# A change to a kernel

A Trainium2 kernel in raw Bass. Each change is traced through the code before it is run; then its result is given, and at the end why.

## The inputs

From the reference program:

~~~python
kernel_name = 'mk_prb_d1_jaxref_r8_047af4'
~~~

The reference program's inputs, by name, type and shape:

~~~text
L0_attn_x: float32 [2, 1024, 128]
L0_attn_qkv_w: float32 [384, 128]
L0_attn_qkv_b: float32 [384]
L0_attn_out_w: float32 [128, 128]
L0_attn_out_b: float32 [128]
L0_ffn_ew: float32 [6, 3]
L0_ffn_act_w: float32 [6]
L0_ffn_We: float32 [20, 128, 128]
L0_ffn_be: float32 [20, 128]
L0_ffn_Wq: float32 [6, 128, 128]
L0_ffn_Wk: float32 [6, 128, 128]
L0_ffn_Wv: float32 [6, 128, 128]
L0_ffn_Wo: float32 [6, 128, 128]
L0_ffn_ln_g: float32 [128]
L0_ffn_ln_b: float32 [128]
~~~

## The kernel

This version passes the check below. Parts that the changes do not touch are left out, as marked.

~~~python
import concourse.bass as bass
from concourse import mybir
from contextlib import ExitStack
F32 = mybir.dt.float32
BF16 = mybir.dt.bfloat16
ACT = mybir.ActivationFunctionType
ALU = mybir.AluOpType
AX = mybir.AxisListType
D = 128
NB, S = 2, 1024
T = NB * S
TT = T // 128
TB = S // 128
CH = 512
NCH = S // CH
HA, DA = 16, 8
HB, DB = 8, 16
NODES, PREV = 6, 5
UP = 8
RING = 4
STAGES = 4
# ... lines 22 to 24 left out
GQ = 256
# ... lines 26 to 32 left out
def edges():
    first, out = 0, []
    for c in range(NODES):
        n = min(c + 1, PREV)
        out.append(((first + n - 1, first, first + n // 2), (c, c - n + 1, c - n + 1 + n // 2)))
        first += n
    return out
KEY_TILES = {"A": [[0], [1, 7], [2, 6], [3, 5], [4]], "B": [[j] for j in range(TB)]}
N_TILES = {kind: len(KEY_TILES[kind]) for kind in "AB"}
N_PROBS = {"A": 5, "B": 4}
MT_SLOT = {"A": 1, "B": 3}
def key_tiles(kind, i):
    out, at = [], 0
    for j in KEY_TILES[kind][i]:
        q0 = 128 * j if kind == "A" else 0
        out.append((j, at, q0))
        at += S - q0
    return out
def query_tiles(kind, i):
    if kind == "B":
        return [(i, 0, S)]
    return [(TB - 1 - j, at, at + S - q0) for j, at, q0 in key_tiles(kind, i)]
def width(kind, i):
    return query_tiles(kind, i)[-1][2]
def pieces(kind, i):
    return [(lo, min(lo + CH, width(kind, i))) for lo in range(0, width(kind, i), CH)]
def last_tile(kind, g):
    return [j for tiles in KEY_TILES[kind] for j in tiles if kind == "B" or 128 * j < GQ * (g + 1)][-1]
N_PIECES = {k: sum(len(pieces(k, j)) for j in range(N_TILES[k])) for k in "AB"}
NODE_AT = {(4, 1): ("node", 0), (4, 5): ("node", 1)}
PREP_AT = {(4, 7): ("q", 0), (5, 1): ("q", 1), (5, 5): ("k", 0), (5, 7): ("k", 1),
           (6, 1): ("v", 0), (6, 5): ("v", 1)}
PREP_A_AT = {(4, 3): ("q", 0), (5, 0): ("q", 1), (5, 3): ("k", 0), (6, 0): ("k", 1),
# ... lines 66 to 73 stand in the diff
TIMES = {"A0": 1, "AL": NB * HA // UP - 2, "AZ": 1, "B0": 1, "BL": (NODES - 1) * NB, "BE": 1, "T": 1}
EXTRA = {"A0": START_AT, "AL": {}, "AZ": PREP_A_AT, "B0": PREP_AT, "BL": {**NODE_AT, **PREP_AT},
         "BE": {**XA_AT, **FIN_AT}, "T": {}}
PREPARES = ("AZ", "B0", "BL")
STEPS = {k: 3 if k == "T" else UP for k in KINDS}
TURNS = {k: N_TILES["A"] if k[0] == "A" else TB for k in KINDS}
def which_turns(kind):
    return "A" if kind[0] == "A" else "B"
def kind_at(kind, k, lag):
    if k - lag >= 0:
        return None if kind == "T" else kind[0]
    return {"A0": None, "AL": "A", "AZ": "A", "B0": "A", "BL": "B", "BE": "B", "T": "B"}[kind]
class Count:
    def __init__(self, **per):
        self.per = {k: per.get(k, 0) for k in KINDS}
    def before(self, kind, r):
        n = sum(self.per[x] * TIMES[x] for x in KINDS[:KINDS.index(kind)])
        return n + r * self.per[kind] if TIMES[kind] > 1 and self.per[kind] else n
    def after(self, kind, r):
        return self.before(kind, r) + self.per[kind]
# ... lines 94 to 101 left out
PREPS = Count(AZ=1, B0=1, BL=1)
# ... lines 103 to 107 left out
N_CONST = 10 + 2 * RING
# ... lines 109 to 112 left out
def piece_no(kind, k, j):
    which = kind_at(kind, k, 2)
# ... lines 115 to 118 left out
def dual_attention_kernel(nc, x, w_qk, w_va, w_oa, b_a, out_b, cos, sin, ew, act_w, we_t, we_q,
                          be, wq, wk, wv, wo, ln_g, ln_b, out):
    ctx = ExitStack()
    with ctx:
# ... lines 123 to 128 left out
        qk_dram = {"A": nc.dram_tensor("dram_qk_a", (2, 6, NB * HA * DA, S), BF16).ap(),
                   "B": nc.dram_tensor("dram_qk_b", (2, 6, NB * HB * DB, S), BF16).ap()}
        raw_dram = {"A": nc.dram_tensor("dram_raw_a", (NB * HA, 128, GQ), F32).ap(),
                    "B": nc.dram_tensor("dram_raw_b", (NB * HB, 128, GQ), F32).ap()}
        rec_dram = {"A": nc.dram_tensor("dram_rec_a", (NB, HA, S), F32).ap(),
                    "B": nc.dram_tensor("dram_rec_b", (NB, HB, S), F32).ap()}
        srcT = sb("srcT", [128, NODES * T])
        xtok = sb("xtok", [128, TT * D])
# ... lines 137 to 139 left out
        probs = [sb(f"probs{s}", [128, S]) for s in range(N_PROBS["B"])]
        vtok_a = sb("vtok_a", [128, TT * D])
# ... lines 142 to 153 left out
        full = [sb(f"full{s}", [128, CH]) for s in range(STAGES)]
        parts = [sb(f"parts{s}", [128, 3, CH], BF16) for s in range(STAGES)]
# ... lines 156 to 169 left out
        be_sb = sb("be_sb", [128, NODES * 3])
# ... lines 171 to 174 left out
        lnb = sb("lnb", [128, D])
        stats = sb("stats", [128, TT * 6])
        mv = sb("mv", [128, TT * 2])
        rstd = sb("rstd", [128, TT])
        power = sb("power", [128, TT])
        zeros = sb("zeros", [128, CH])
        fin = sb("fin", [128, T])
        raw_w = srcT[:, 2 * T:5 * T]
        we_t_sb = raw_w[:, 0:NODES * 3 * D]
        we_q_sb = raw_w[:, NODES * 3 * D:NODES * 4 * D]
        w4_sb = raw_w[:, NODES * 4 * D:NODES * 8 * D]
        xn = fin
        exps = {"B": probs, "A": probs + [rec_b]}
        s1 = [pb(f"s1_{n}", [128, S]) for n in range(2)]
        s2 = [pb(f"s2_{n}", [128, CH]) for n in range(2)]
# ... lines 190 to 203 stand in the diff
        x_in = [sem(f"x_in{n}") for n in range(NB)]
        qk_in = [sem(f"qk_in{n}") for n in range(RING)]
        mrow_in = [sem(f"mrow_in{n}") for n in range(RING)]
        ctx_out = [sem(f"ctx_out{n}") for n in range(2)]
        written = sem("written")
        a_written = [sem(f"a_written{n}") for n in range(STAGES)]
        half = [s1[n // 2][:, n % 2 * CH:(n % 2 + 1) * CH] for n in range(4)]
        misc_rows = misc[0:3 * TB, 0:64].bitcast(BF16)
        def need(eng, s, value):
            if isinstance(value, int) and value <= 0:
                return
            eng.wait_ge(s, value)
# ... lines 216 to 234 left out
        def _(sp):
            xt = x.rearrange("(t p) d -> p t d", p=128)
            def load_x(h):
                sp.dma_start(xtok[:, h * S:(h + 1) * S].rearrange("p (t d) -> p t d", d=D),
                             xt[:, h * TB:(h + 1) * TB, :]).then_inc(x_in[h], 16)
# ... lines 240 to 248 left out
            sp.dma_start(ewb[:, :], ew.partition_broadcast(128)).then_inc(wb_in, 16)
            sp.dma_start(actb[:, :], act_w.partition_broadcast(128)).then_inc(wb_in, 16)
            sp.dma_start(be_sb[:, :], be).then_inc(wb_in, 16)
            sp.dma_start(we_t_sb, we_t).then_inc(wb_in, 16)
            sp.dma_start(we_q_sb.rearrange("p (n d) -> p n d", n=NODES),
                         we_q.rearrange("n p d -> p n d")).then_inc(wb_in, 16)
            for n, w in enumerate((wq, wk, wv, wo)):
                sp.dma_start(w4_sb[:, n * NODES * D:(n + 1) * NODES * D].rearrange("p (n d) -> p n d", n=NODES),
# ... lines 257 to 273 stand in the diff
                sp.wait_ge(s, 3 * 16)
            def load_unit(kind, r, k, b):
                which = "B" if kind[0] == "B" or (kind, k) == ("AZ", UP) else "A"
                row = 0 if (kind, k) == ("AZ", UP) else head_row(kind, r, k, b)
                dims, slot = (DA, DB)[which == "B"], k % RING
                if k < UP:
                    need(sp, pv_done, added(kind, r, k - RING))
                else:
                    need(sp, written, 4 * 3 * 16 * PREPS.after(kind, r))
                for op, dst in ((0, qs[slot]), (1, ks[slot])):
                    sp.dma_start(dst[0:6 * dims, :],
                                 qk_dram[which][op, :, bass.ds(row * dims, dims), :]
                                 ).then_inc(qk_in[slot], 16)
            sp.wait_ge(dve_const, 3 * RING)
            sp.wait_ge(pool_const, N_CONST)
# ... lines 289 to 291 left out
            def read_contexts(kind, r, b):
                which, heads, width = ("A", HA, DA) if kind == "B0" else ("B", HB, DB)
# ... lines 294 to 303 left out
            def spread_reciprocals(kind, r, b):
                which, heads, width = ("A", HA, DA) if kind == "B0" else ("B", HB, DB)
                cols = heads * S // 128
                sp.wait_ge(rec_ready, NORMS.after(kind, r))
# ... lines 308 to 310 left out
                sp.wait_ge(rec_out, 16 * NORMS.after(kind, r))
                for n, batch in enumerate(norm_batches(kind, b)):
                    dst = table[:, n * S:(n + 1) * S] if which == "A" else rec_b[:, :]
                    src = rec_dram[which][bass.ds(batch, 1), :, :].rearrange("o h n -> (o h) n")
                    sp.dma_start(dst, src.unsqueeze(1).broadcast_to([heads, width, S])).then_inc(rec_in, 16)
            def phase(kind, r, c, b):
                ph = PHASES.before(kind, r)
                for k in range(STEPS[kind]):
# ... lines 319 to 326 left out
                    if NORMS.per[kind] and k == 2:
                        for s in ctx_out:
                            sp.wait_ge(s, 16 * (UP // 2) * ph)
                        sp.wait_ge(prep_ps, PREP_STEPS.before(kind, r))
                        if kind == "T":
                            sp.wait_ge(fin_ps, 2)
                        read_contexts(kind, r, b)
                    if NORMS.per[kind] and k == (2 if kind == "T" else 3):
                        spread_reciprocals(kind, r, b)
                    if kind_at(kind, k, 1):
                        sp.wait_ge(mrow_sb, u)
                        sp.dma_start(qs[(k - 1) % RING][MROW:KALL, :].rearrange("a (i n) -> a i n", n=128),
                                     mrows[(k - 1) % 2][:, :]).then_inc(mrow_in[(k - 1) % RING], 16)
                    if kind == "A0" and 2 <= k < 2 + 2 * NCH:
                        write_a(2 * NCH + k - 2)
                    if kind == "A0" and k == UP - 1:
                        for s in a_written:
                            sp.wait_ge(s, 2 * 3 * 16)
                    if kind in PREPARES and k == 5:
                        need(sp, node_ready, 2 * NODE_PHASES.after(kind, r))
                        need(sp, prep_ps, PREP_STEPS.before(kind, r))
                        sp.dma_start(vsrc[:, :], srcT[:, bass.ds((c + 1) // 2 * T + b * S, S)]
# ... lines 349 to 356 stand in the diff
            for b in range(NB):
                sp.wait_ge(out_ready, b + 1)
                sp.dma_start(out.rearrange("(t p) d -> p t d", p=128)[:, b * TB:(b + 1) * TB, :],
                             fin[:, b * S:(b + 1) * S].rearrange("p (t d) -> p t d", d=D)).then_inc(stored, 16)
            sp.wait_ge(stored, 16 * NB)
            for s in ctx_out:
                sp.wait_ge(s, 16 * UP // 2 * (NB * HA // UP + NODES * NB))
            sp.wait_ge(written, 4 * 3 * 16 * NODES * NB)
            sp.wait_ge(rec_out, 16 * NORMS.after("T", 0))
        @block.gpsimd
        def _(pool):
            pl = nc.gpsimd
            pl.memset(ident[:, :], 0.0).then_inc(pool_const, 1)
            pl.memset(mask_q[:, :], 0.0).then_inc(pool_const, 1)
            pl.memset(mask_k[:, :], 0.0).then_inc(pool_const, 1)
            pool.wait_ge(pool_const, 3)
            pl.affine_select(out=ident[:, :], in_=ident[:, :], pattern=[[-1, 128]], compare_op=ALU.not_equal,
                             fill=1.0, base=0, channel_multiplier=1).then_inc(pool_const, 1)
            pl.memset(power[:, :], -0.5).then_inc(pool_const, 1)
            pool.wait_ge(pool_const, 5)
            pl.tensor_copy(ident_h[:, :], ident[:, :]).then_inc(pool_const, 1)
            for n in range(NB):
                pool.wait_ge(ln_stats, n + 1)
                pl.tensor_tensor(rstd[:, n * TB:(n + 1) * TB], rstd[:, n * TB:(n + 1) * TB],
                                 power[:, n * TB:(n + 1) * TB], ALU.pow).then_inc(ln_pow, 1)
            pl.affine_select(out=mask_q[:, :], in_=mask_q[:, :], pattern=[[-1, 128]], compare_op=ALU.is_ge,
                             fill=MASKED, base=0, channel_multiplier=1).then_inc(pool_const, 1)
            pl.affine_select(out=mask_k[:, :], in_=mask_k[:, :], pattern=[[1, 128]], compare_op=ALU.is_ge,
                             fill=MASKED, base=0, channel_multiplier=-1).then_inc(pool_const, 1)
            pl.memset(ones_row[:, :], 1.0).then_inc(pool_const, 1)
            pl.memset(zeros[:, :], 0.0).then_inc(pool_const, 1)
            pool.wait_ge(dve_const, 3 * RING)
            for s in range(RING):
                pl.memset(vs[s][:, :, LROW:LROW + 1], 1.0).then_inc(pool_const, 1)
            for s in range(RING):
                pool.wait_ge(pool_const, N_CONST - RING + s)
                pl.memset(ks[s][MROW:128, :], 1.0).then_inc(pool_const, 1)
            pool.wait_ge(pool_const, N_CONST)
            def low_part(n):
# ... lines 396 to 403 stand in the diff
                    u = UP * ph + k
                    if kind_at(kind, k, 1):
                        v, nm, mp = u - 1, neg_max[(k - 1) % 2], mparts[(k - 1) % 2]
                        pool.wait_ge(max_done, MAXIMA.before(kind, r) + (steps_before(kind, k, 0) if k else 0))
                        need(pool, mt_ready, v - 1)
                        pl.tensor_tensor(mp[:, 0:TB], nm[:, :], zeros[:, 0:TB], ALU.add).then_inc(max_parts, 1)
                        pool.wait_ge(max_parts, 4 * v + 1)
                        pl.tensor_tensor(mres[:, :], nm[:, :], mp[:, 0:TB], ALU.subtract).then_inc(max_parts, 1)
                        pool.wait_ge(max_parts, 4 * v + 2)
                        pl.tensor_tensor(mp[:, TB:2 * TB], mres[:, :], zeros[:, 0:TB], ALU.add).then_inc(max_parts, 1)
                        pool.wait_ge(max_parts, 4 * v + 3)
                        pl.tensor_tensor(mp[:, 2 * TB:3 * TB], mres[:, :], mp[:, TB:2 * TB],
                                         ALU.subtract).then_inc(max_parts, 1)
                    if kind != "T":
                        which = kind[0]
                        dims = (DA, DB)[which == "B"]
                        batch = {"A0": 0, "AL": r, "AZ": 1, "B0": 0, "BL": b * -1 + 1, "BE": 1}[kind]
                        head = {"AL": (r * -1 + 1) * UP, "AZ": UP}.get(kind, 0) + k
                        need(pool, pv_done, added(kind, r, k - RING))
                        if kind in ("A0", "AL") and k == 0:
                            pool.wait_ge(va_sb, TT // 4 if kind == "AL" else TB // 4)
                        if which == "B":
                            pool.wait_ge(v_ready, NCH * PREPS.before(kind, r))
                        src = (vtok_a, vtok_b)[which == "B"][:, :].rearrange("p (t d) -> p t d", d=D)
# ... lines 428 to 438 stand in the diff
                        pool.wait_ge(bias_used, 2)
                        pl.tensor_copy(cur[:, 0:2 * D], comp[:, 0:2 * D]).then_inc(cur_ready, 1)
                        pl.tensor_copy(cur_bias[:, 0:2], bias_b[:, 0:2]).then_inc(cur_ready, 1)
                    if kind == "BL" and k == 0:
                        pool.wait_ge(mrow_sb, u - 1)
                        pl.tensor_tensor(cur[:, 0:2 * D], comp[:, bass.ds(c * 5 * D, 2 * D)], zeros[:, 0:2 * D],
                                         ALU.add).then_inc(cur_ready, 1)
                        pl.tensor_copy(cur[:, 2 * D:4 * D], comp[:, bass.ds(c * 5 * D - 2 * D, 2 * D)]
                                       ).then_inc(cur_ready, 1)
                        pl.tensor_copy(cur_bias[:, 0:2], bias_b[:, bass.ds(c * 3, 2)]).then_inc(cur_ready, 1)
                        pl.tensor_copy(cur_bias[:, 2:3], bias_b[:, bass.ds(c * 3 - 1, 1)]).then_inc(cur_ready, 1)
                    if NORMS.per[kind] and k == (2 if kind == "T" else 3):
                        pool.wait_ge(rec_in, 16 * NORMS.after(kind, r))
                        pool.wait_ge(ctx_in, 16 * (S // GQ) * NORMS.after(kind, r))
# ... lines 453 to 456 left out
                        else:
                            pl.tensor_tensor(ctx_b[:, :], ctx_b[:, :], rec_b[:, :], ALU.mult).then_inc(ctx_ready, 1)
                    if kind in PREPARES and k in (5, 6):
                        for n in {5: (0, 1), 6: (2, 3)}[k]:
                            g = 4 * PREPS.before(kind, r) + n
                            f, p = full[n % STAGES], parts[n % STAGES]
                            pool.wait_ge(prep_full, g + 1)
                            pl.tensor_tensor(f[:, :], f[:, :], p[:, 0, :], ALU.subtract).then_inc(parts_done, 1)
                            pool.wait_ge(parts_done, 3 * g + 1)
                            pl.tensor_tensor(p[:, 1, :], f[:, :], zeros[:, :], ALU.add).then_inc(parts_done, 1)
                            pool.wait_ge(parts_done, 3 * g + 2)
                            pl.tensor_tensor(p[:, 2, :], f[:, :], p[:, 1, :], ALU.subtract).then_inc(parts_done, 1)
            walk(pool, phase)
            for n in range(NB):
                pool.wait_ge(fin_stats, n + 1)
                pl.tensor_tensor(rstd[:, n * TB:(n + 1) * TB], rstd[:, n * TB:(n + 1) * TB],
                                 power[:, n * TB:(n + 1) * TB], ALU.pow).then_inc(fin_pow, 1)
        @block.scalar
        def _(act):
            def transposed(g):
                act.wait_ge(xt_ps, g + 1)
                nc.scalar.copy(srcT[:, g * CH:(g + 1) * CH], half[g]).then_inc(xt_sb, 1)
            def high_part(n):
                act.wait_ge(rope_full, n + 1)
                need(act, a_written[n % STAGES], 3 * 16 * (n // STAGES))
                nc.scalar.copy(parts[n % STAGES][:, 0, :], full[n % STAGES][:, :]).then_inc(rope_hi, 1)
            def middle_part(n):
                act.wait_ge(rope_res, n + 1)
# ... lines 485 to 491 stand in the diff
                    nc.scalar.activation(comp[:, (5 * n + w) * D:(5 * n + w + 1) * D],
                                         half[n % 4][:, w * D:(w + 1) * D], ACT.Copy,
                                         scale=ewb[:, 3 * n + w:3 * n + w + 1]).then_inc(comp_sb, 1)
            transposed(0)
            transposed(1)
            for n in range(2 * NCH):
                high_part(n)
# ... lines 499 to 510 stand in the diff
                for k in range(STEPS[kind]):
                    u = UP * ph + k
                    for i in range(TURNS[kind]):
                        which = kind_at(kind, k, 2)
                        if which and i < N_TILES[which]:
                            x0 = PIECES.before(kind, r) + piece_no(kind, k, i)
                            scale = (SCALE_A, SCALE_B)[which == "B"]
                            buf = exps[which][i % N_PROBS[which]]
                            need(act, pv_done, added(kind, r, k - 3) + i - N_PROBS[which] + 1)
                            for n, (lo, hi) in enumerate(pieces(which, i)):
# ... lines 521 to 524 left out
                        if i == 0 and kind_at(kind, k, 3):
                            act.wait_ge(pv_done, added(kind, r, k - 3))
                            need(act, ctx_out[(k - 3) % 2], 16 * ((UP // 2) * ph + (k - 3) // 2))
                            nc.scalar.copy(csb[(k - 3) % 2][:, :], cps[:, 0:GQ]).then_inc(ctx_sb, 1)
                        if i == MT_SLOT[which_turns(kind)] + 1 and kind_at(kind, k, 1):
                            act.wait_ge(mt_ready, u)
                            need(act, mrow_in[(k - 3) % RING], 16 * (2 * ph + (k - 3) // RING + 1)
                                 if kind_at(kind, k, 3) else 0)
                            nc.scalar.copy(mrows[(k - 1) % 2][:, :], misc_rows).then_inc(mrow_sb, 1)
                        if kind == "A0" and 1 <= k <= 2 * NCH and i == 2:
                            high_part(2 * NCH + k - 1)
                        if kind == "A0" and 1 <= k <= 2 * NCH and i == 4:
                            middle_part(2 * NCH + k - 1)
                        done = (k, i - 1) if i else (k - 1, TURNS[kind] - 1)
                        if done in EXTRA[kind]:
                            extra(kind, r, c, b, ph, *EXTRA[kind][done])
            def extra(kind, r, c, b, ph, what, w):
                preps = PREPS.before(kind, r)
                steps = PREP_STEPS.before(kind, r) + (prep_no(kind, what, w) if kind in PREPARES else 0)
                if what == "node":
                    act.wait_ge(prep_ps, steps)
                    act.wait_ge(cur_ready, CUR_FIRST + CUR_COPIES.after(kind, r))
                    nc.scalar.activation(srcT[:, bass.ds(c * T + b * S + w * CH, CH)], misc[:, :], ACT.Identity,
                                         bias=cur_bias[:, 2:3]).then_inc(node_ready, 1)
                elif what in ("q", "k"):
                    n = 2 * (what == "k") + w
                    act.wait_ge(prep_ps, steps)
                    act.wait_ge(cur_ready, CUR_FIRST + CUR_COPIES.after(kind, r))
                    need(act, written, 4 * 3 * 16 * preps)
                    bias = cur_bias[:, (what == "k"):(what == "k") + 1]
                    nc.scalar.activation(full[n % STAGES][:, :], misc[:, :], ACT.Identity, bias=bias)
                    nc.scalar.activation(parts[n % STAGES][:, 0, :], misc[:, :], ACT.Identity, bias=bias
                                         ).then_inc(prep_full, 1)
                elif what == "v":
                    act.wait_ge(prep_ps, steps)
                    need(act, vs_ready, UP * ph)
                    nc.scalar.copy(vtok_b[:, bass.ds(b * TB * D + w * CH, CH)], misc[:, :]).then_inc(v_ready, 1)
                elif what == "va":
                    act.wait_ge(va_ps, w + 1)
                    nc.scalar.copy(vtok_a[:, w * CH:(w + 1) * CH], misc[:, :]).then_inc(va_sb, 1)
                elif what == "fin":
                    act.wait_ge(fin_ps, w + 1)
                    nc.scalar.copy(fin[:, w * CH:(w + 1) * CH], misc[:, :]).then_inc(fin_sb, 1)
            walk(act, phase)
            for w in range(2):
                act.wait_ge(fin_ps, 2 + w + 1)
                nc.scalar.copy(fin[:, S + w * CH:S + (w + 1) * CH], misc[:, :]).then_inc(fin_sb, 1)
        @block.vector
        def _(dve):
            ve = nc.vector
            order = [0]
            def after(ins):
                order[0] += 1
                ins.then_inc(dve_order, 1)
                dve.wait_ge(dve_order, order[0])
            def moments(src, t0, tiles):
# ... lines 581 to 583 left out
                for t in range(t0, t0 + tiles):
                    last = ve.bn_aggr(mv[:, 2 * t:2 * t + 2], stats[:, 6 * t:6 * t + 6])
                after(last)
            for s in range(RING):
                for ring in (qs[s][:, :], ks[s][:, :], vs[s][:, :, :]):
                    ve.memset(ring, 0.0).then_inc(dve_const, 1)
            for n in range(NB):
                dve.wait_ge(x_in[n], 16)
                moments(xtok, n * TB, TB)
                ve.tensor_scalar_add(rstd[:, n * TB:(n + 1) * TB], mv[:, 2 * n * TB + 1:2 * (n + 1) * TB:2], EPS_A
                                     ).then_inc(ln_stats, 1)
            for t in range(TT):
                if t % TB == 0:
# ... lines 597 to 606 stand in the diff
                dve.wait_ge(rot_ps, m + 1)
                need(dve, rope_full, n)
                ve.scalar_tensor_tensor(rope[h][:, :], bank[:, :], bias_a[:, 2 * op + h:2 * op + h + 1],
                                        table[:, h * S + w * CH:h * S + (w + 1) * CH], ALU.add, ALU.mult
                                        ).then_inc(rot_done, 1)
                if h:
                    dve.wait_ge(rot_done, m + 1)
                    need(dve, a_low, n - STAGES + 1)
                    ve.tensor_tensor(full[n % STAGES][:, :], rope[0][:, :], rope[1][:, :], ALU.add
                                     ).then_inc(rope_full, 1)
            dve.wait_ge(wa_in, 16 * 6)
# ... lines 618 to 626 stand in the diff
                                 actb[:, n:n + 1], None, ALU.mult)
                last = ve.tensor_scalar(comp[:, (5 * n + 4) * D:(5 * n + 5) * D], we_q_sb[:, n * D:(n + 1) * D],
                                        ewb[:, 3 * n:3 * n + 1], None, ALU.mult)
            last.then_inc(wo_ready, 1)
            def biases(w):
                dve.wait_ge(bias_ps, w + 1)
                if w == 0:
                    ve.tensor_tensor(vbias[:, :], misc[:, 0:3 * NODES], ewb[:, :], ALU.mult).then_inc(bias_used, 1)
                    dve.wait_ge(bias_used, 1)
                    after(ve.tensor_copy(bias_b[:, :], vbias[:, :]))
                    after(ve.tensor_tensor(bias_b[:, 2:3 * NODES:3], be_sb[:, 0:3 * NODES:3], ewb[:, 0:3 * NODES:3],
                                           ALU.mult))
                elif w == 1:
                    ve.tensor_tensor(bias_b[:, 2:3 * NODES:3], misc[:, 0:NODES], bias_b[:, 2:3 * NODES:3],
                                     ALU.add).then_inc(bias_used, 1)
                elif w == 2:
                    ve.tensor_tensor(row_o[:, :], misc[0:1, 0:128], row_o[:, :], ALU.add)
# ... lines 644 to 652 stand in the diff
                    u = UP * ph + k
                    for i in range(TURNS[kind]):
                        if kind != "T":
                            if i == 0:
                                need(dve, max_parts, 4 * (u - 1))
                            n = steps_before(kind, k, 0) + i
                            dve.wait_ge(s1_ready, MAXIMA.before(kind, r) + n + 1)
                            for t, lo, hi in query_tiles(kind[0], i):
                                last = ve.tensor_reduce(neg_max[k % 2][:, t:t + 1], s1[n % 2][:, lo:hi], AX.X,
                                                        ALU.max, negate=True)
                            last.then_inc(max_done, 1)
                        if NORMS.per[kind] and (k, i) == ((2, 7) if kind == "T" else (3, 1)):
                            dve.wait_ge(sums_in, 16 * NORMS.after(kind, r))
                            cols = (HA if kind == "B0" else HB) * S // 128
                            for n in range(NORMS.per[kind]):
                                ve.reciprocal(sums[:, n * cols:(n + 1) * cols], sums[:, n * cols:(n + 1) * cols]
                                              ).then_inc(rec_ready, 1)
                        what, g = EXTRA[kind].get((k, i), ("", 0))
                        if what == "bias":
                            biases(g)
# ... lines 673 to 678 stand in the diff
            def finish(n):
                dve.wait_ge(fin_sb, NCH * (n + 1))
                moments(fin, n * TB, TB)
                ve.tensor_scalar_add(rstd[:, n * TB:(n + 1) * TB], mv[:, 2 * n * TB + 1:2 * (n + 1) * TB:2], EPS_B
                                     ).then_inc(fin_stats, 1)
                dve.wait_ge(fin_pow, n + 1)
                for t in range(n * TB, (n + 1) * TB):
                    last = ve.tensor_scalar(fin[:, t * D:(t + 1) * D], fin[:, t * D:(t + 1) * D], mv[:, 2 * t:2 * t + 1],
                                            rstd[:, t:t + 1], ALU.subtract, ALU.mult)
                after(last)
                f3 = fin[:, n * S:(n + 1) * S].rearrange("p (t d) -> p t d", d=D)
                after(ve.tensor_tensor(f3, f3, lng[:, :].unsqueeze(1).broadcast_to([128, TB, D]), ALU.mult))
                ve.tensor_tensor(fin[:, n * S:(n + 1) * S], fin[:, n * S:(n + 1) * S], xtok[:, n * S:(n + 1) * S],
                                 ALU.add).then_inc(out_ready, 1)
# ... lines 693 to 696 left out
        def _(pe):
# ... lines 698 to 700 left out
            pe.wait_ge(pool_const, 4)
            def transposes(batch):
                for t in range(batch * TB, (batch + 1) * TB):
                    pe.wait_ge(xn_ready, t + 1)
                    last = te.transpose(half[t // 4][:, t % 4 * 128:(t % 4 + 1) * 128], xn[:, t * D:(t + 1) * D],
# ... lines 706 to 708 left out
            def rotate(m, bank):
                chunk, w = m // 4, m % 4
                mm(bank[:, :], w_a[:, w * D:(w + 1) * D], srcT[:, chunk * CH:(chunk + 1) * CH]).then_inc(rot_ps, 1)
            def values_a(g, bank):
                for t in range(4):
                    last = mm(bank[:, t * D:(t + 1) * D], srcT[:, (4 * g + t) * D:(4 * g + t + 1) * D],
# ... lines 715 to 721 stand in the diff
                              w4_sb[:, (w * NODES + n) * D:(w * NODES + n + 1) * D])
                last.then_inc(comp_ps, 1)
            transposes(0)
            pe.wait_ge(wqk_in, 16)
            for m in range(4 * NCH):
                pe.wait_ge(xt_sb, m // 4 + 1)
                need(pe, rot_done, m - 3)
# ... lines 729 to 743 stand in the diff
                        for x in range(3):
                            last = mm(misc[:, 3 * n + x:3 * n + x + 1],
# ... lines 746 to 751 stand in the diff
                                  vbias[:, 3 * n + 2:3 * n + 3])
                elif w == 2:
                    mm(misc[0:1, 0:128], bias_a[:, 4:5], w_a[:, 5 * D:6 * D])
                    last = mm(misc[0:1, 128:256], bias_b[:, 3 * NODES - 1:3 * NODES], ident[:, :])
# ... lines 756 to 761 stand in the diff
                    need(pe, ctx_sb, u)
                    pe.wait_ge(vs_ready, u + 1)
                for j, at, q0 in key_tiles(which, i):
                    for g in range(q0 // GQ, S // GQ):
                        lo, hi = max(g * GQ, q0), (g + 1) * GQ
                        last = te.matmul(cps[g * VW:(g + 1) * VW, lo - g * GQ:GQ], vs[k % RING][:, j, :],
                                         exps[which][i % N_PROBS[which]][:, at + lo - q0:at + hi - q0],
                                         start=(i == 0), stop=(j == last_tile(which, g)),
                                         tile_position=(0, g * VW))
                last.then_inc(pv_done, 1)
            def release(kind, r, what, w):
                preps = PREPS.before(kind, r)
# ... lines 774 to 792 left out
            def extra(kind, r, c, b, what, w):
                cols = slice(w * CH, (w + 1) * CH)
                if what == "node":
                    pe.wait_ge(ctx_ready, NORMS.after(kind, r))
                    pe.wait_ge(cur_ready, CUR_FIRST + CUR_COPIES.after(kind, r))
# ... lines 798 to 800 left out
                elif what in ("q", "k"):
# ... lines 802 to 804 left out
                    pe.wait_ge(cur_ready, CUR_FIRST + CUR_COPIES.after(kind, r))
                    at = (c // PREV if op else c) * T + b * S + w * CH
                    mm(misc[:, :], cur[:, op * D:(op + 1) * D], srcT[:, bass.ds(at, CH)]).then_inc(prep_ps, 1)
                elif what == "v":
                    pe.wait_ge(vsrc_in, 16 * PREPS.after(kind, r))
# ... lines 810 to 815 left out
                elif what == "rot":
                    pe.wait_ge(xt_sb, w // 4 + 1)
# ... lines 818 to 838 left out
            def phase(kind, r, c, b):
                ph = PHASES.before(kind, r)
                for k in range(STEPS[kind]):
                    u = UP * ph + k
                    which = kind_at(kind, k, 2)
                    for i in range(TURNS[kind]):
# ... lines 845 to 863 left out
                        if kind != "T":
# ... lines 865 to 880 left out
                            last.then_inc(s1_ready, 1)
# ... lines 882 to 894 left out
            for w in range(NCH):
                pe.wait_ge(fin_sb, NCH + w)
                last_node(1, w, NORMS.after("T", 0))
def rotation_tables():
    import numpy as np
    half = DA // 2
# ... lines 901 to 906 left out
def kernel(**inputs):
# ... lines 908 to 912 left out
    w, bias = a["attn_qkv_w"], a["attn_qkv_b"]
# ... lines 914 to 939 left out
~~~

## The check

Each version is built for the chip and then run in the instruction-level simulator with its race detector on. The run must end, and the outputs must be finite and agree with the reference within bounds. A version can fail by a data race, a semaphore race, a deadlock, NaN or inf, wrong values, a read of memory that it has not written, or a refusal by the build. The simulator fills memory that was never written with NaN and refuses most reads of bytes that still belong to an earlier tile.

## Change 1, to the kernel above

~~~diff
--- before.py
+++ after.py
@@ -66,8 +66,7 @@
              (6, 3): ("v", 0), (7, 0): ("v", 1)}
 XA_AT = {(1, 1): ("xa", 0), (1, 5): ("xa", 1), (2, 1): ("xa", 2), (2, 5): ("xa", 3)}
 FIN_AT = {(4, 1): ("fin", 0), (4, 5): ("fin", 1)}
-START_AT = {**{(0, i): ("bias", i) for i in range(4)},
-            (0, 4): ("rot", 8), (1, 0): ("rot", 9), (1, 3): ("rot", 10), (2, 0): ("rot", 11),
+START_AT = {(0, 0): ("bias", 1), (0, 1): ("bias", 2), (0, 2): ("bias", 3), (0, 4): ("rot", 8), (1, 0): ("rot", 9), (1, 3): ("rot", 10), (2, 0): ("rot", 11),
             (2, 3): ("rot", 12), (3, 0): ("rot", 13), (3, 3): ("rot", 14), (4, 0): ("rot", 15),
             (4, 3): ("va", 2), (5, 0): ("va", 3)}
 KINDS = ["A0", "AL", "AZ", "B0", "BL", "BE", "T"]
@@ -190,14 +189,14 @@
         cps = pb("cps", [128, CH])
         misc = pb("misc", [128, CH])
         sems = ("wqk_in wa_in wb_in dve_const pool_const ln_stats ln_pow xn_ready xt_ps xt_sb dve_order rot_ps rot_done "
-                "rope_full rope_hi rope_res rope_mid a_low va_ps va_sb comp_ps comp_sb wo_ready bias_ps bias_used "
+                "rope_full rope_hi rope_res rope_mid a_low va_ps va_sb comp_ps comp_sb wo_ready bias_ps bias_used x_ready "
                 "cur_ready s1_ready max_done max_parts "
                 "mt_ready mrow_sb s2_ready exp_done pv_done ctx_sb vs_ready prep_ps prep_full parts_done v_ready "
                 "node_ready vsrc_in sums_in ctx_in rec_ready rec_out rec_in ctx_ready xa_ps xa_done fin_ps fin_sb "
                 "fin_stats fin_pow out_ready stored")
         (wqk_in, wa_in, wb_in, dve_const, pool_const, ln_stats, ln_pow, xn_ready, xt_ps, xt_sb, dve_order, rot_ps, rot_done,
          rope_full, rope_hi, rope_res, rope_mid, a_low, va_ps, va_sb, comp_ps, comp_sb, wo_ready, bias_ps,
-         bias_used, cur_ready, s1_ready, max_done,
+         bias_used, x_ready, cur_ready, s1_ready, max_done,
          max_parts, mt_ready, mrow_sb, s2_ready, exp_done, pv_done, ctx_sb, vs_ready, prep_ps, prep_full,
          parts_done, v_ready, node_ready, vsrc_in, sums_in, ctx_in, rec_ready, rec_out, rec_in, ctx_ready, xa_ps,
          xa_done, fin_ps, fin_sb, fin_stats, fin_pow, out_ready, stored) = [sem(n) for n in sems.split()]
@@ -257,17 +256,18 @@
                              w.rearrange("n p d -> p n d")).then_inc(wb_in, 16)
             sp.dma_start(lng[:, :], ln_g.partition_broadcast(128)).then_inc(wb_in, 16)
             sp.dma_start(lnb[:, :], ln_b.partition_broadcast(128)).then_inc(wb_in, 16)
-            def write_parts(which, n, rows, op, w, done):
+            def write_parts(which, n, rows, op, w, done, parts_ready):
                 for part, (lo, hi, step) in enumerate((Q_ROWS, K_ROWS)[op]):
                     groups = len(range(lo, hi, step))
+                    sp.wait_ge(*parts_ready[part])
                     sp.dma_start(qk_dram[which][op, lo:hi:step, rows, w * CH:(w + 1) * CH
                                                 ].rearrange("r p s -> p r s"),
                                  parts[n % STAGES][:, part:part + 1, :].broadcast_to([128, groups, CH])
                                  ).then_inc(done, 16)
             def write_a(n):
                 b, w, op = n // (2 * NCH), n // 2 % NCH, n % 2
-                sp.wait_ge(a_low, n + 1)
-                write_parts("A", n, slice(b * 128, (b + 1) * 128), op, w, a_written[n % STAGES])
+                write_parts("A", n, slice(b * 128, (b + 1) * 128), op, w, a_written[n % STAGES],
+                            [(rope_hi, n + 1), (rope_mid, n + 1), (a_low, n + 1)])
             for n in range(2 * NCH):
                 write_a(n)
             for s in a_written:
@@ -349,8 +349,9 @@
                                      ).then_inc(vsrc_in, 16)
                     if kind in PREPARES and k in (5, 6):
                         for n in {5: (0, 1), 6: (2, 3)}[k]:
-                            sp.wait_ge(parts_done, 3 * (4 * PREPS.before(kind, r) + n + 1))
-                            write_parts("B", n, bass.ds(b * 128, 128), n // 2, n % 2, written)
+                            g = 4 * PREPS.before(kind, r) + n
+                            write_parts("B", n, bass.ds(b * 128, 128), n // 2, n % 2, written,
+                                        [(prep_full, g + 1), (parts_done, 3 * g + 2), (parts_done, 3 * g + 3)])
                     if k == UP - 1 and kind not in ("BE", "T"):
                         load_unit(kind, r, UP, b)
             walk(sp, phase)
@@ -396,8 +397,16 @@
                 pool.wait_ge(rope_mid, n + 1)
                 pl.tensor_tensor(parts[n % STAGES][:, 2, :], full[n % STAGES][:, :], parts[n % STAGES][:, 1, :],
                                  ALU.subtract).then_inc(a_low, 1)
-            for n in range(2 * NCH):
-                low_part(n)
+            def rest(n):
+                pool.wait_ge(rope_hi, n + 1)
+                pl.tensor_tensor(full[n % STAGES][:, :], full[n % STAGES][:, :], parts[n % STAGES][:, 0, :],
+                                 ALU.subtract).then_inc(rope_res, 1)
+            rest(0)
+            for n in range(1, 2 * NCH):
+                if n < 2 * NCH - 1:
+                    rest(n)
+                low_part(n - 1)
+            low_part(2 * NCH - 1)
             def phase(kind, r, c, b):
                 ph = PHASES.before(kind, r)
                 for k in range(STEPS[kind]):
@@ -428,11 +437,14 @@
                         pl.tensor_copy(vs[k % RING][:, :, 0:dims],
                                        src[:, bass.ds(batch * TB, TB), bass.ds(head * dims, dims)]
                                        ).then_inc(vs_ready, 1)
+                    if kind == "A0" and k == 0:
+                        pool.wait_ge(bias_used, 4)
+                        xt3 = xtok[:, :].rearrange("p (t d) -> p t d", d=D)
+                        pl.tensor_tensor(xt3, xt3, lnb[:, :].unsqueeze(1).broadcast_to([128, TT, D]), ALU.add
+                                         ).then_inc(x_ready, 1)
                     if kind == "A0" and 1 <= k <= 2 * NCH:
                         n = 2 * NCH + k - 1
-                        pool.wait_ge(rope_hi, n + 1)
-                        pl.tensor_tensor(full[n % STAGES][:, :], full[n % STAGES][:, :], parts[n % STAGES][:, 0, :],
-                                         ALU.subtract).then_inc(rope_res, 1)
+                        rest(n)
                         low_part(n)
                     if kind == "A0" and k == UP - 1:
                         pool.wait_ge(comp_sb, 3 * NODES)
@@ -485,7 +497,7 @@
                 nc.scalar.copy(parts[n % STAGES][:, 1, :], full[n % STAGES][:, :]).then_inc(rope_mid, 1)
             def values_a(g):
                 act.wait_ge(va_ps, g + 1)
-                nc.scalar.copy(vtok_a[:, g * CH:(g + 1) * CH], half[g]).then_inc(va_sb, 1)
+                nc.scalar.copy(vtok_a[:, g * CH:(g + 1) * CH], half[2 + g]).then_inc(va_sb, 1)
             def products(n):
                 for w in range(3):
                     act.wait_ge(comp_ps, n + 1)
@@ -499,12 +511,15 @@
                 if n == 0:
                     transposed(2)
                     transposed(3)
-                if n == 2 * NCH - 1:
-                    values_a(0)
-                    values_a(1)
+                if n == 2:
+                    act.wait_ge(wb_in, 16 * 11)
+                    products(0)
                 middle_part(n)
-            act.wait_ge(wb_in, 16 * 11)
-            for n in range(NODES):
+                if n == 2:
+                    products(1)
+            for g in range(TB // 4):
+                values_a(g)
+            for n in range(2, NODES):
                 products(n)
             def phase(kind, r, c, b):
                 ph = PHASES.before(kind, r)
@@ -597,10 +612,6 @@
                     dve.wait_ge(ln_pow, t // TB + 1)
                 ve.tensor_scalar(xn[:, t * D:(t + 1) * D], xtok[:, t * D:(t + 1) * D], mv[:, 2 * t:2 * t + 1],
                                  rstd[:, t:t + 1], ALU.subtract, ALU.mult).then_inc(xn_ready, 1)
-            def rest(n):
-                dve.wait_ge(rope_hi, n + 1)
-                ve.tensor_tensor(full[n % STAGES][:, :], full[n % STAGES][:, :], parts[n % STAGES][:, 0, :],
-                                 ALU.subtract).then_inc(rope_res, 1)
             def turn(m, bank):
                 n, h = m // 2, m % 2
                 w, op = n // 2 % NCH, n % 2
@@ -618,9 +629,10 @@
             for n in range(2 * NCH):
                 for h in range(2):
                     turn(2 * n + h, (s2[0], s2[1], cps, misc)[(2 * n + h) % 4])
-                if n >= 1:
-                    rest(n - 1)
-            rest(2 * NCH - 1)
+            n = 2 * NCH - 1
+            dve.wait_ge(rope_hi, n + 1)
+            ve.tensor_tensor(full[n % STAGES][:, :], full[n % STAGES][:, :], parts[n % STAGES][:, 0, :],
+                             ALU.subtract).then_inc(rope_res, 1)
             dve.wait_ge(wb_in, 16 * 11)
             for n in range(NODES):
                 ve.tensor_scalar(comp[:, (5 * n + 3) * D:(5 * n + 4) * D], w4_sb[:, (3 * NODES + n) * D:(3 * NODES + n + 1) * D],
@@ -644,9 +656,7 @@
                     ve.tensor_copy(row_n[:, :], misc[0:1, 128:256]).then_inc(bias_used, 1)
                 else:
                     ve.tensor_tensor(lnb[:, :], misc[:, 0:128], lnb[:, :], ALU.add).then_inc(bias_used, 1)
-                    dve.wait_ge(bias_used, 4)
-                    xt3 = xtok[:, :].rearrange("p (t d) -> p t d", d=D)
-                    after(ve.tensor_tensor(xt3, xt3, lnb[:, :].unsqueeze(1).broadcast_to([128, TT, D]), ALU.add))
+            biases(0)
             def phase(kind, r, c, b):
                 ph = PHASES.before(kind, r)
                 for k in range(STEPS[kind]):
@@ -673,6 +683,7 @@
                         if what == "rot":
                             turn(g, misc)
                         if what == "xa":
+                            dve.wait_ge(x_ready, 1)
                             dve.wait_ge(xa_ps, g + 1)
                             ve.tensor_tensor(xtok[:, g * CH:(g + 1) * CH], misc[:, :], xtok[:, g * CH:(g + 1) * CH],
                                              ALU.add).then_inc(xa_done, 1)
@@ -715,7 +726,7 @@
                               w_a[:, 4 * D:5 * D])
                 last.then_inc(va_ps, 1)
             def products(n):
-                need(pe, *(va_sb, n + 1) if n < 2 else (xt_sb, min(n + 1, 4)))
+                need(pe, va_sb, min(n - 1, 2))
                 need(pe, comp_sb, 3 * (n - 3))
                 for w in range(3):
                     last = mm(half[n % 4][:, w * D:(w + 1) * D], we_t_sb[:, (3 * n + w) * D:(3 * n + w + 1) * D],
@@ -729,15 +740,15 @@
                 rotate(m, (s2[0], s2[1], cps, misc)[m % 4])
                 if m == 3:
                     transposes(1)
+                if m == 11:
+                    pe.wait_ge(wb_in, 16 * 11)
+                    products(0)
+                if m == 13:
+                    products(1)
             pe.wait_ge(wa_in, 16 * 6)
             for g in range(TB // 4):
-                values_a(g, half[g])
-            pe.wait_ge(wb_in, 16 * 11)
-            for n in range(NODES):
-                products(n)
-            pe.wait_ge(comp_sb, 3 * NODES)
-            pe.wait_ge(rot_done, 4 * NCH)
-            pe.wait_ge(pool_const, N_CONST)
+                pe.wait_ge(xt_sb, 3 + g)
+                values_a(g, half[2 + g])
             def biases(w):
                 if w == 0:
                     for n in range(NODES):
@@ -746,6 +757,7 @@
                                       w4_sb[:, (x * NODES + n) * D:(x * NODES + n + 1) * D],
                                       be_sb[:, 3 * n + x:3 * n + x + 1])
                 elif w == 1:
+                    pe.wait_ge(bias_used, 1)
                     pe.wait_ge(wo_ready, 1)
                     for n in range(NODES):
                         last = mm(misc[:, n:n + 1], comp[:, (5 * n + 3) * D:(5 * n + 4) * D],
@@ -756,6 +768,12 @@
                 else:
                     last = mm(misc[:, 0:128], ones_row[:, :], row_o[:, :])
                 last.then_inc(bias_ps, 1)
+            pe.wait_ge(rot_done, 4 * NCH)
+            biases(0)
+            for n in range(2, NODES):
+                products(n)
+            pe.wait_ge(comp_sb, 3 * NODES)
+            pe.wait_ge(pool_const, N_CONST)
             def context(which, u, i, k, exp_no):
                 pe.wait_ge(exp_done, exp_no)
                 if i == 0:
~~~

### Trace

1. Hunks in order.
- START_AT drops ("bias", 0) and moves bias 1, 2, 3 to turns (0,0), (0,1), (0,2).
- The semaphore `x_ready` is added to both lists.
- SP `write_parts` waits per part on `rope_hi`/`rope_mid`/`a_low` or `prep_full`/`parts_done`.
- Pool takes over `rest(n)` for n = 0, 1, 2 and later 4..7, and the `xtok += lnb` add.
- ACT `values_a` reads `half[2 + g]`. ACT `products(0)` and `products(1)` move into the high/middle loop at n == 2.
- DVE keeps only rest number 3, loses the xtok add, calls `biases(0)` before its phases, and waits `x_ready` before "xa".
- PE puts `products(0)` at m == 11 and `products(1)` at m == 13, changes the `need` in products, moves `values_a` to `half[2 + g]`, and runs `biases(0)` before `products(2..5)`.

2. Semaphore names: the string gains `x_ready` after `bias_used`, and the tuple gains it after `bias_used`. The positions agree.

3. SP `write_parts`: part 0 needs `parts[.][:, 0]`, from ACT `high_part`, which increments `rope_hi`. Part 1 needs `rope_mid` n+1. Part 2 needs `a_low` n+1. For B, g = 4·PREPS + n. `prep_full` g+1 covers slot 0. Pool writes p[:,1] as its second increment, 3g+2, and p[:,2] as its third, 3g+3. Each threshold matches its writer.

4. Is `rope_res` now raised by two engines in an unordered way? Pool raises it for n = 0, 1, 2 and DVE for n = 3. DVE first waits `rope_hi` 4. ACT issues `high_part(3)` only after `middle_part(2)`, which waits on `rope_res` 3 (its own wait is `rope_res` n+1 by the n-th use; its first line is left out). So Pool's three increments precede DVE's. That pairing is ordered, provided ACT gets through n == 2.

5. Pool's start loop: rest(0); n=1: rest(1), low_part(0); n=2: rest(2), low_part(1); n=3: low_part(2); then low_part(3). rest(1) waits `rope_hi` 2. ACT reaches `high_part(1)` after `middle_part(0)`, which needs only rest(0). There is no cycle here. `low_part(2)` waits `rope_mid` 3, which needs ACT past its n == 2 block.

6. Does PE feed that n == 2 block? ACT runs `act.wait_ge(wb_in, 16 * 11)`, then `products(0)`, whose first line is `act.wait_ge(comp_ps, n + 1)`, that is, comp_ps ≥ 1. The matching PE call is under `if m == 11:` inside `for m in range(4 * NCH)`. NCH = S // CH = 1024 // 512 = 2, so m takes 0..7. Trips by hand: m=0 uses s2[0]; m=3 adds transposes(1); m=7 uses misc and is the last. Neither 11 nor 13 occurs. PE never issues products(0) or products(1), and it never executes `pe.wait_ge(wb_in, 16 * 11)`, whose only other copy was removed from after values_a.

7. How far does PE go? `wa_in` 96 is loaded by SP. For values_a, `xt_sb` 3 and 4 come from ACT transposed(2) and (3) at n == 0, whose sources are transposes(1) at m == 3. values_a then overwrites half[2] and half[3] after ACT has read them, and that is ordered. Next comes `pe.wait_ge(rot_done, 4 * NCH)`, value 8. DVE turns 0..7 depend on `rot_ps`, its own `rope_full`, and `a_low` n-3, which is 0 at n = 3. None of those depends on ACT past n == 2, so 8 is reached.

8. PE then runs `biases(0)`: mm into misc with `w4_sb[:, (x * NODES + n) * D:...]` and `be_sb[:, 3 * n + x:...]`. Those bytes are written by SP DMAs that raise only `wb_in`. Could PE hold an indirect order behind them? PE's waits so far are pool_const, xn_ready, wqk_in, xt_sb, rot_done and wa_in. Pool's printed start has no wb_in wait. DVE's wb_in wait is printed after its turns and after its wait for rope_hi 4. ACT's wb_in wait comes at n == 2, after xt_sb 4, and ACT signals nothing after it. The wa_in transfers are other transfers, and the Trainium skill's "DMA: Bandwidth & Descriptors" states that only a DMA's full completion count orders a reader behind it; a shared queue does not. Nothing therefore orders the w4_sb and be_sb writes before this read. Whether the bytes have landed is timing. The missing order is the same on every schedule.

9. After that PE enters products(2): `need(pe, va_sb, min(n - 1, 2))` is va_sb ≥ 1. ACT raises va_sb in values_a, placed after its high/middle loop. ACT is parked at comp_ps ≥ 1, and PE has raised comp_ps zero times. PE waits for ACT and ACT for PE. DVE stops at rope_hi 4 (only three given), Pool at rope_mid 3, and SP at write_a(2) part 1. That is a certain hang, reached after step 8's reads.

10. Remaining places. PE's bias w == 1 waits bias_used 1, which DVE gives in biases(0). Its misc rewrite for w == 1 is thus ordered behind DVE's read. Pool's xtok add waits bias_used 4, after lnb is complete; DVE "xa" waits x_ready before touching xtok. xtok's earlier reader is DVE's normalisation, before bias_used 4. All operands of the Pool add are in SBUF, which Pool may access. These close.

11. Weighing. Two faults share one root, the unreachable m == 11 and m == 13. PE reads w4_sb and be_sb in biases(0) with no wait on wb_in, an unordered access present on every schedule. The mutual wait between comp_ps and va_sb follows it in PE's program order and is also certain. A race detector that checks each access should meet the read first; if it let the read pass, the run would hang. The forecast is a data race, with deadlock the close second.

Verdict before the run: it fails with a data race (chance of passing: 2 in 100).

### Result

The version failed with a data race.

~~~text
RaceCondition: Single-core race (core 0)
READ(be_sb) without proper synchronization with prior op WRITE(be_sb) that updates wb_in to 48, but this READ only waited on wb_in >= 0. The prior op is SDMA packets on HWDGE queue of SP (qSPDynamicHW) engines 0,1,2,3,4,5,6,7,8,9,10,11,12,13,14,15 (#11 on engine 0).
Prior Instruction I-63 :  SP DMACopy out=[dt.float32@be_sb_set:[[18, 128], [1, 18]]] in=[dt.float32@in_be_set:[[18, 128], [1, 18]]] queue=qSPDynamicHW mode=Copy oob_is_err=True cce_op=AluOpType.bypass single_packet=False ant_dge_precooked=True  update:S[wb_in]+=16
Current Instruction I-6440 :  PE Matmult wait:S[rot_done]>=8 out=[dt.float32@misc_set:[[512, 128], [1, 1]]] in=[dt.float32@be_sb_set:[[18, 128], [1, 1]], dt.float32@srcT_set+7168:[[12288, 128], [1, 128]]] start_tensor_calc=True stop_tensor_calc=True tile_size=(128, 128) tile_position=(0, 0) 
~~~

## Trying a fix

Step 8 found this race: the PE read of be_sb behind rot_done >= 8 has no wb_in wait, while its DMA raises wb_in to 48. By step 6, m == 11 and m == 13 are unreachable. Reachable values supply both the wait and step 9's missing comp_ps counts.

~~~diff
--- before.py
+++ after.py
@@ -741,8 +741,8 @@
                 if m == 3:
                     transposes(1)
-                if m == 11:
+                if m == 5:
                     pe.wait_ge(wb_in, 16 * 11)
                     products(0)
-                if m == 13:
+                if m == 7:
                     products(1)
             pe.wait_ge(wa_in, 16 * 6)
~~~

At m == 5, PE waits for all eleven wb_in transfers, so biases(0) is covered. half[0] and half[1] are free because m == 4 waited xt_sb >= 2. Both products are issued without needing ACT past n == 2, so comp_ps reaches 2 and va_sb can follow. The main risk is a second fault, hidden until now, around misc, bias_used or x_ready in left-out release lines; the printed counts close. Chance of passing: 86 in 100.

The patched version passed the check.

The run confirms that the read race is gone and that the run ends with values in bounds; the patched version was not run on a chip. The patch cures the fault: `wb_in` 176 stands before `biases(0)` and both `products` calls are issued. No part of the change is given up. The forecast's risk over release lines was a guess at left-out code, and the run did not show it.

## Why change 1 failed

The Trainium skill's page "DMA: Bandwidth & Descriptors" gives the rule: loaded bytes are ordered before a reader only by the full completion count. Before the change, PE ran `pe.wait_ge(wb_in, 16 * 11)` unconditionally after `values_a`, ahead of all `products` and `biases` calls. The change left that wait only under `if m == 11:`, which m in 0..7 never meets, so `biases(0)` read `be_sb` and `w4_sb` with no wait on `wb_in`.

A chip is harmed too (not run). The read could take stale bytes. By the code, PE would in any case then stop at `va_sb` 1 while ACT stops at `comp_ps` 1.

The trace in hindsight. The trace's forecast was right by the true cause. Step 6 decided it by running m over 0..7, and step 8 followed the missing wait to `be_sb` and `w4_sb`.

Step 1 has one false item: "Pool takes over `rest(n)` for n = 0, 1, 2 and later 4..7". Pool already did that subtraction inline for 4..7, so only 0, 1 and 2 moved. Step 10 names only the normalisation as earlier reader of `xtok`; `moments(xtok, n * TB, TB)` reads it too, also on DVE.

Step 4 says of `middle_part` that "its first line is left out". That is false: the kernel prints it, `act.wait_ge(rope_res, n + 1)`, so the order that step 4 draws from it rests on printed code.

The result settles that the unordered read is met first. The hang of step 9 was not run to, but follows from the printed waits; the patched version does not have it.

To carry over. When a change moves a wait or a producing call under `if m == ...` inside a loop, compute the loop's bounds from the constants and check that the trip exists. If it does not, look for every later read that the lost wait covered and every engine that waits on the lost call.
